# A change to a kernel

A Trainium2 kernel in raw Bass. Each change is traced through the code before it is run; then its result is given, and at the end why.

## The inputs

The reference program's inputs, by name, type and shape:

~~~text
L0_attn_x: float32 [4, 512, 128]
L0_attn_W_q: float32 [128, 128]
L0_attn_b_q: float32 [128]
L0_attn_W_k: float32 [128, 128]
L0_attn_b_k: float32 [128]
L0_attn_W_v: float32 [128, 128]
L0_attn_b_v: float32 [128]
L0_attn_W_o: float32 [128, 128]
L0_attn_b_o: float32 [128]
L0_ffn_ln1_g: float32 [128]
L0_ffn_ln1_b: float32 [128]
L0_ffn_ln2_g: float32 [128]
L0_ffn_ln2_b: float32 [128]
L0_ffn_wq: float32 [128, 128]
L0_ffn_bq: float32 [128]
L0_ffn_wk: float32 [128, 128]
L0_ffn_bk: float32 [128]
L0_ffn_wv: float32 [128, 128]
L0_ffn_bv: float32 [128]
L0_ffn_wo: float32 [128, 128]
L0_ffn_bo: float32 [128]
L0_ffn_gate_w: float32 [128, 8]
L0_ffn_gate_b: float32 [8]
L0_ffn_w1: float32 [8, 128, 512]
L0_ffn_b1: float32 [8, 512]
L0_ffn_w2: float32 [8, 512, 128]
L0_ffn_b2: float32 [8, 128]
L1_attn_w_in: float32 [384, 128]
L1_attn_b_in: float32 [384]
L1_attn_w_out: float32 [128, 128]
L1_attn_b_out: float32 [128]
L1_ffn_wi_w: float32 [512, 128]
L1_ffn_wo_w: float32 [128, 512]
L1_ffn_lora_As: float32 [8, 16, 128]
L1_ffn_lora_Bs: float32 [8, 512, 16]
L1_ffn_top_k_indices: int32 [2]
L1_ffn_top_k_values: float32 [2]
~~~

## The kernel

This version passes the check below. Parts that the changes do not touch are left out, as marked.

~~~python
from contextlib import ExitStack
import concourse.bass as bass
from concourse import mybir
F32 = mybir.dt.float32
BF16 = mybir.dt.bfloat16
I32 = mybir.dt.int32
U32 = mybir.dt.uint32
ALU = mybir.AluOpType
ACT = mybir.ActivationFunctionType
AX = mybir.AxisListType.X
P = 128
NB, S = 4, 512
TB = S // P
H, DH = 16, 8
HALF = P // 2
E, F = 8, 512
# ... lines 17 to 21 left out
MASKED = -1e30
NPROD = 6
MROWS = 3
QPART = [0, 0, 0, 1, 1, 2]
KPART = [0, 1, 2, 0, 1, 0]
ROWS = NPROD * DH + 13
STACKED = 2 * (NPROD - 1 + 4) * 16
NPT = 8
NQK = 3
VW = 41
TILES = 16
SLOTS = TILES + E - 1
AHEAD = 2
PAD_TILES = 6
PAD_AT = range(0, SLOTS, PAD_TILES)
ROW = P + 1
WE = 2 * F + FB + P
TWO_ONES = 1.0019378662109375
# ... lines 40 to 52 left out
    False: [[[(kb, 0, 0, S // 2)], [(kb, S // 2, S // 2, S)]] for kb in range(TB)],
    True: [[[(kb, kb * P, kb * P, (kb + 1) * P) for kb in (0, 1)], [(kb, kb * P, kb * P, (kb + 1) * P) for kb in (2, 3)]],
           [[(0, 0, P, 3 * P)], [(0, 2 * P, 3 * P, S), (2, 3 * P, 3 * P, S)]],
           [[(1, 0, 2 * P, 3 * P)], [(1, P, 3 * P, S)]]],
}
# ... lines 58 to 85 stand in the diff
        now = [x for x in due if x[0] <= upto]
        due = [x for x in due if x[0] > upto]
        out.extend(x[1:] for x in sorted(now, key=lambda x: x[0]))
    q = -LEAD
    lead = [(i / 8 - LEAD, i / 8 - LEAD + 1 / 8, None) for i in range(int(8 * LEAD))]
    body = [(Q + i / nstep[Q], Q + (i + 1) / nstep[Q], (Q, i)) for Q in range(len(quads)) for i in range(nstep[Q])]
    for begin, end, own in lead + body:
        while jobs and jobs[0][0] <= begin:
            out.append(jobs.pop(0)[1:])
        emit_due(slot)
        to = min(end + LEAD, len(quads))
        target = sum(nstep[:int(to)]) + (to - int(to)) * (nstep[int(to)] if to < len(quads) else 0)
        while done1 < len(pass1) and done1 + 1 <= target + 1e-6:
            n, g, c, t = pass1[done1]
            out.append(("p1", n, (g, c, t)))
            done1 += 1
            if (c, t) == (len(PASS1[causal_of[n]]) - 1, 1):
                out.append(("split", n, g))
                due.append((slot + M_LATER, "m", n, g))
        if own:
            Q, i = own
            n, g = quads[Q]
            out.append(("p2", n, (g, i // 2, i % 2)))
            if i % 2:
# ... lines 110 to 120 stand in the diff
            out.append(jobs.pop(0)[1:])
        emit_due(slot)
        slot += 1
    assert done1 == len(pass1)
    return out
def program(nc, d):
    with ExitStack() as ctx:
# ... lines 128 to 142 left out
        stats = sb("stats", [P, TILES, 6])
        mv = sb("mv", [P, TILES, 2])
        rstd = sb("rstd", [P, TILES])
# ... lines 146 to 148 left out
        hT = sb("hT", [P, S])
        q32 = sb("q32", [P, 2, S])
        parts = sb("parts", [P, 2, 3, S], BF16)
        qs = [sb(f"qs{i}", [P, H // 2, S], BF16) for i in range(NQK)]
        ks = [sb(f"ks{i}", [P, H // 2, S], BF16) for i in range(NQK)]
        va = [sb(f"va{i}", [P, TB, H, VW]) for i in range(2)]
        blockm = sb("blockm", [P, 2, 2, 2, 16])
# ... lines 156 to 168 left out
        onT = sb("onT", [P, S])
        upd = sb("upd", [P, TB, P])
        upd2 = onT[:, :].rearrange("p (i c) -> p i c", i=TB)
        identf = sb("identf", [P, P])
        identb = sb("identb", [P, P], BF16)
        mask_q = sb("mask_q", [P, 2, 2, P], BF16)
        mask_k = sb("mask_k", [P, 2, 2, P], BF16)
        eye = sb("eye", [P, TB, HALF], BF16)
# ... lines 177 to 191 left out
        pref_i = sb("pref_i", [P, TILES, E], I32)
        pref = sb("pref", [P, TILES, E])
# ... lines 194 to 196 left out
        earlier = sb("earlier", [P, P], BF16)
        onesb = sb("onesb", [P, P], BF16)
        count_i = sb("count_i", [P, SLOTS + AHEAD], I32)
        count = sb("count", [P, SLOTS + AHEAD])
        lower_e = sb("lower_e", [P, E, E])
# ... lines 202 to 227 left out
        numbers_t = sb("numbers_t", [P, TILES], U32)
        pad_row = sb("pad_row", [P, P])
        pad_number = sb("pad_number", [P, SLOTS], U32)
# ... lines 231 to 247 left out
        const_first = sem("const_first")
        const_done = sem("const_done")
        cleared = sem("cleared")
# ... lines 251 to 264 left out
        a_full = sem("a_full")
        a_free = sem("a_free")
        b_full = sem("b_full")
        b_free = sem("b_free")
        rem_done = [sem("q_rem_done"), sem("k_rem_done")]
        mid_cast = [sem("q_mid_cast"), sem("k_mid_cast")]
        lo_done = [sem("q_lo_done"), sem("k_lo_done")]
        qk_loaded = sem("qk_loaded")
# ... lines 273 to 299 left out
        expert_ready = sem("expert_ready")
        tile_down = sem("tile_down")
        y_ready = sem("y_ready")
        y_sent = [sem("y_sent0"), sem("y_sent1")]
# ... lines 304 to 310 stand in the diff
            dict(wq=wperm[:, 2, :], wk=wperm[:, 3, :], wv=wraw[:, 6, :], wo=wraw[:, 7, :], n=1,
                 g=ones_col[:, :], b=zero_col[:, :], causal=True, moe=False, nan_guard=False),
            dict(wq=wperm[:, 4, :], wk=wperm[:, 5, :], wv=wT[:, 2, :], wo=wT[:, 3, :], n=2,
                 g=ones_col[:, :], b=zero_col[:, :], causal=True, moe=False, nan_guard=True),
# ... lines 315 to 322 left out
        for kind, w in ORDER:
            phases.append((kind, w, dict(c)))
            if kind == "attn":
                c["attn"] += 1
            elif kind == "moe":
# ... lines 328 to 330 left out
                c["up"] += SLOTS * FB
                c["relu"] += SLOTS * FB
# ... lines 333 to 342 left out
        for kind, w, cnt in phases:
            if kind == "attn":
                for b in range(NB):
                    batch.append(dict(b=b, w=W[w], xd=cnt["xd"] + b, first=cnt["xd"] == 0, y=cnt["y"]))
        for n, N in enumerate(batch):
            N["moes"] = sum(M["w"]["moe"] for M in batch[:n])
            N["guards"] = sum(M["w"]["nan_guard"] for M in batch[:n])
        causal_of = [N["w"]["causal"] for N in batch]
        wl = []
        rest = [(experts[:, e, 0:F], d["L0_ffn_w1"][e]) for e in range(E)]
# ... lines 353 to 355 left out
        def projection_bias(c_, v_):
            o = v_.rearrange("(t s e) -> s e t", s=2, e=DH)
# ... lines 358 to 361 left out
        for j, n in enumerate(("L0_attn_W_q", "L0_attn_W_k", "L0_attn_W_v", "L0_attn_W_o")):
            rest.append(weight(4 + j, n))
        rest.append((wraw[:, 8:11, :], d["L1_attn_w_in"].rearrange("(a p) d -> p a d", p=P)))
        rest.append((wraw[:, 11, :], d["L1_attn_w_out"]))
        for c_, v_ in enumerate((d["L0_attn_b_q"], d["L0_attn_b_k"], b_in[0:P], b_in[P:2 * P])):
            rest += projection_bias(2 + c_, v_)
        for j, v_ in enumerate((d["L0_ffn_bv"], d["L0_attn_b_v"], b_in[2 * P:3 * P])):
            (rest if j else wl).append((bvb[:, j, :], v_.partition_broadcast(P)))
        for j, v_ in enumerate((d["L0_ffn_bo"], d["L0_attn_b_o"], d["L1_attn_b_out"])):
            (rest if j else wl).append((bob[:, j, :], v_.partition_broadcast(P)))
        for j, n in enumerate(("L0_ffn_ln1_g", "L0_ffn_ln1_b", "L0_ffn_ln2_g", "L0_ffn_ln2_b")):
            (rest if j > 1 else wl).append((gcol[:, j:j + 1], d[n].rearrange("(p o) -> p o", o=1)))
        rest += [
            *[(experts[:, e, F:2 * F].rearrange("p (a h) -> p a h", h=P),
               d["L0_ffn_w2"][e].rearrange("(a p) h -> p a h", p=P)) for e in range(E)],
# ... lines 377 to 379 left out
            (experts[:, :, 2 * F + FB:WE], d["L0_ffn_b2"].partition_broadcast(P)),
            (gw[:, :], d["L0_ffn_gate_w"]),
            (gbb[:, :], d["L0_ffn_gate_b"].partition_broadcast(P)),
            (tkv[:, :], d["L1_ffn_top_k_values"].partition_broadcast(P)),
# ... lines 384 to 389 stand in the diff
        A_JOBS, B_JOBS = ("p1", "v", "o", "out"), ("p2", "hT", "q", "k", "m", "onT")
        def number(plan):
            for ev in plan:
                name = ev[0]
                if name in A_JOBS:
                    at_a[ev] = ordinal["a"]
                    ordinal["a"] += 1
                if name in B_JOBS:
                    at_b[ev] = ordinal["b"]
# ... lines 399 to 408 left out
                elif name == "evac":
# ... lines 410 to 412 left out
            totals.append((ordinal["a"], ordinal["b"], len(at_evac)))
            plans.append(plan)
        for members in segments:
            number(segment(members, causal_of, len(rest) + 1 if members[0] == 0 else 0))
# ... lines 417 to 420 left out
        def wait(eng, s, n):
            if not isinstance(n, int) or n > 0:
                eng.wait_ge(s, n)
        def apart(eng, s, n):
            wait(eng, s, n)
            if not isinstance(n, int):
                eng.sem_inc(stood_apart, 1)
        known = {}
        def need(eng, s, n):
            key = (eng.engine, s.name)
            if n > known.get(key, 0):
                eng.wait_ge(s, n)
                known[key] = n
        block = ctx.enter_context(nc.Block())
        everything = (lntmp[:, :], rstd[:, :], rstd2[:, :], mv[:, :, 1], minus_half[:, :])
        def ln_pool(g, n, batches=1, first=0):
            lntmp, rstd, rstd2, var, minus_half = (t[:, TB * first:TB * (first + batches)] for t in everything)
# ... lines 438 to 441 left out
            g.tensor_tensor(rstd, lntmp, minus_half, ALU.pow).then_inc(ln_rstd, 1)
            apart(g, ln_rstd, n * 7 + 2)
            g.tensor_copy(rstd2, rstd).then_inc(ln_rstd, 7 * batches - 2)
        def ln_everything(v, cnt, src):
            n = cnt["ln"]
            v.wait_ge(ln_x, n)
            for half in range(2):
                for b in (2 * half, 2 * half + 1):
                    v.wait_ge(x_done, cnt["xd"] - NB + 1 + b)
                    for j in range(TB):
                        v.bn_stats(stats[:, b * TB + j, :], tile(src, b, j)).then_inc(ln_stat, 1)
                v.wait_ge(ln_stat, n * 8 + (2 * half + 1) * 8)
                for j in range(8 * half, 8 * half + 8):
                    v.bn_aggr(mv[:, j, :], stats[:, j, :]).then_inc(ln_stat, 1)
# ... lines 456 to 478 left out
        def final_p1(n, g):
            return "p1", n, (g, len(PASS1[causal_of[n]]) - 1, 1)
        def final_p2(n, g):
            return "p2", n, (g, len(PASS2[causal_of[n]]) - 1, 1)
# ... lines 483 to 486 left out
        def rstd_steps(n):
            return sum(7 if N["w"]["moe"] else 2 for N in batch[:n])
        def score_pieces(pe, pieces, diagonal, banks, stationary, moving, mask):
            ends = [None, None]
            for m_, (i, col, c0, c1) in enumerate(pieces):
# ... lines 492 to 495 left out
            for half in range(2 if diagonal else 0):
                for s in range(2):
                    blocks = banks[s].rearrange("p (i c) -> p i c", c=P)
                    ends[s] = pe.matmul(blocks[:, :, HALF * half:HALF * (half + 1)],
                                        mask[HALF * s:HALF * (s + 1), s, half, :], eye[HALF * s:HALF * (s + 1), :, :],
                                        start=False, stop=(half == 1), skip_group_check=True)
            return ends
        def attention_pe(pe, plan):
# ... lines 504 to 510 stand in the diff
                    ka = at_a[ev]
                    need(pe, a_free, ka - 1)
                if name in B_JOBS:
                    o = at_b[ev]
                    need(pe, b_free, o - 1 if name == "p2" else o - 2)
                if name == "hT":
                    need(pe, at_norm, n + 1)
                    for i in range(TB):
                        ins = pe.transpose(b_tiles(o)[:, i, :], lnx[:, i, :], identf[:, :])
                    ins.then_inc(b_full, 1)
                elif name in ("q", "k"):
                    need(pe, b_free, at_b[("hT", n, None)] + 1)
                    pe.matmul(b_bank(o), w["w" + name], hT[:, :], start=True, stop=True).then_inc(b_full, 1)
                elif name == "v":
                    need(pe, b_free, at_b[("hT", n, None)] + 1)
                    for i in range(TB):
                        ins = pe.matmul(a_tiles(ka)[:, i, :], hT[:, i * P:(i + 1) * P], w["wv"], start=True, stop=True)
                    ins.then_inc(a_full, 1)
                elif name == "p1":
                    g, c_, t = at
                    need(pe, qk_loaded, (n + 1) * STACKED)
                    if w["causal"]:
                        need(pe, const_done, NCONST)
                    rows = [slice(HALF * s, HALF * s + ROWS) for s in range(2)]
                    ends = score_pieces(pe, PASS1[w["causal"]][c_], w["causal"] and c_ == 0,
                                        [pair_of(ka)[:, s, :] for s in range(2)],
                                        [qs[n % NQK][rows[s], 2 * g + t, :] for s in range(2)],
                                        [ks[n % NQK][rows[s], 2 * g + t, :] for s in range(2)], mask_q)
                    ends[1].then_inc(a_full, 1)
                elif name == "m":
                    need(pe, m_parts, 4 * at_quad[(n, at)] + 4)
                    pe.transpose(b_bank(o)[0:48, 0:HALF].bitcast(BF16),
                                 mpart[:, :, :, :].rearrange("p s r c -> p (s r c)"), identb[:, :]).then_inc(b_full, 1)
                elif name == "p2":
                    g, c_, t = at
# ... lines 546 to 551 left out
                    for s in range(2):
                        ends[s].then_inc(b_full, 1)
                elif name == "pv":
                    g, c_, half = at
                    odd, pieces = g % 2, VALUES[w["causal"]][c_][half]
                    need(pe, a_free, at_a[("v", n, None)] + 1)
                    need(pe, b_free, at_b[("p2", n, (g, c_, 1))] + 2)
                    if not odd and c_ == 0 and half == 0:
                        need(pe, pv_free, at_evac[(n, g // 2)])
                    for m_, (kb, col, q0, q1) in enumerate(pieces):
                        begins = not odd and c_ == 0 and half == 0 and m_ == 0
                        ends_ = odd and ev == final_pv(n, g) and m_ == len(pieces) - 1
                        for j in range(4):
                            k_ = at_step[("p2", n, (g, c_, j // 2))] % NPT
                            from_ = S * (j % 2) + col
                            ins = pe.matmul(pv_bank[32 * j:32 * j + 32, q0:q1],
                                            va[n % 2][:, kb, 4 * g + j, 0 if odd else DH + 1:VW - DH - 1 if odd else VW],
                                            pt[:, k_, from_:from_ + q1 - q0], start=begins, stop=bool(ends_),
                                            skip_group_check=True)
                    ins.then_inc(pv_done, 1)
                elif name == "o":
                    need(pe, pv_free, at_evac[(n, at)] + 1)
                    for i in range(TB):
                        ins = pe.transpose(a_tiles(ka)[:, i, :], ot[:, i * P:(i + 1) * P], identf[:, :])
                    ins.then_inc(a_full, 1)
                elif name == "onT":
                    need(pe, a_free, at_a[("o", n, 1)] + 1)
                    for i in range(TB):
                        ins = pe.transpose(b_tiles(o)[:, i, :], on[:, i, :], identf[:, :])
                    ins.then_inc(b_full, 1)
                elif name == "out":
                    need(pe, b_free, at_b[("onT", n, None)] + 1)
                    for i in range(TB):
                        ins = pe.matmul(a_tiles(ka)[:, i, :], onT[:, i * P:(i + 1) * P], w["wo"], start=True, stop=True)
                    ins.then_inc(a_full, 1)
# ... lines 587 to 593 stand in the diff
                if name in B_JOBS:
                    o = at_b[ev]
                    need(a, b_full, o + 1)
                if name == "hT":
                    if n:
                        need(a, a_full, at_a[("v", n - 1, None)] + 1)
                    a.activation(hT[:, :], b_bank(o), ACT.Identity, bias=w["b"], scale=w["g"]).then_inc(b_free, 1)
                elif name in ("q", "k"):
# ... lines 602 to 604 left out
                    need(a, lo_done[c_], n)
                    a.activation(q32[:, c_, :], b_bank(o), ACT.Identity, bias=bcols[:, col:col + 1], scale=scale)
                    need(a, qk_loaded, n * STACKED)
                    a.activation(parts[:, c_, 0, :], b_bank(o), ACT.Identity, bias=bcols[:, col:col + 1],
                                 scale=scale).then_inc(b_free, 1)
                elif name in ("qmid", "kmid"):
                    c_ = 0 if name == "qmid" else 1
                    need(a, rem_done[c_], n + 1)
                    a.activation(parts[:, c_, 1, :], q32[:, c_, :], ACT.Copy).then_inc(mid_cast[c_], 1)
                elif name == "m":
                    need(a, m_loaded, 32 * at_m[(n, at)])
                    a.activation(mrow[:, :], b_bank(o)[0:48, 0:HALF].bitcast(BF16), ACT.Copy).then_inc(b_free, 1)
                elif name == "p2":
                    g, c_, t = at
                    k_ = at_step[ev]
                    if k_ >= NPT:
                        need(a, pv_done, pv_of_step[k_ - NPT] + 1)
                    width = max(col + q1 - q0 for _, col, q0, q1 in PASS2[w["causal"]][c_])
                    for s in range(2):
                        need(a, b_full, o + s + 1)
                        a.activation(pt[:, k_ % NPT, S * s:S * s + width], b_bank(o + s)[:, 0:width],
                                     ACT.Exp).then_inc(b_free, 1)
                elif name == "evac":
                    need(a, pv_done, at_pv[final_pv(n, 2 * at + 1)] + 1)
# ... lines 629 to 634 stand in the diff
                        need(a, guard_done, 2 * N["guards"])
                    a.activation(onT[:, :], b_bank(o), ACT.Copy).then_inc(b_free, 1)
        def first_weights(v):
            v.wait_ge(w_loaded, 16 * len(wl))
# ... lines 639 to 656 stand in the diff
                if name in A_JOBS:
                    ka = at_a[ev]
                    need(v, a_full, ka + 1)
                if name == "stats":
                    if N["first"]:
# ... lines 662 to 676 left out
                elif name == "norm":
                    need(v, at_rstd, rstd_steps(n + 1))
                    if n:
                        need(v, b_full, at_b[("hT", n - 1, None)] + 1)
                    r_ = a_rstd2 if w["moe"] else a_rstd
                    for j in range(TB):
                        ins = v.tensor_scalar(lnx[:, j, :], tile(x, N["b"], j), a_mv[:, j, 0:1], r_[:, j:j + 1],
                                              ALU.subtract, ALU.mult)
# ... lines 685 to 701 stand in the diff
                                    a_tiles(ka).rearrange("p i (h e) -> p i h e", e=DH),
                                    bvb[:, w["n"]:w["n"] + 1, :].rearrange("p o (h e) -> p o h e", e=DH)
                                    .broadcast_to([P, TB, H, DH]), ALU.add).then_inc(a_free, 1)
                elif name == "p1":
                    g, c_, t = at
                    need(v, m_parts, 4 * (at_quad[(n, g)] - 1))
                    if w["causal"]:
                        width = max(col + k1 - k0 for _, col, k0, k1 in PASS1[True][c_])
                        v.tensor_reduce(blockm[:, g % 2, :, t, PLACES[c_]],
                                        pair_of(ka)[:, :, 0:width].rearrange("p s (b c) -> p s b c", c=P), AX, ALU.max,
                                        negate=True).then_inc(a_free, 1)
                        if ev == final_p1(n, g):
                            need(v, a_free, ka + 1)
                            v.tensor_reduce(negm[:, g % 2].rearrange("p s t i -> p (s t i)"),
                                            blockm[:, g % 2].rearrange("p s t (i k) -> p (s t i) k", k=TB), AX,
# ... lines 717 to 720 left out
                elif name == "o":
                    if at == 0 and n:
                        need(v, b_full, at_b[("onT", n - 1, None)] + 1)
                    if at_evac[(n, at)]:
                        need(v, a_free, at_a[round_before(n, at)] + 1)
                    o4 = a_tiles(ka).rearrange("p i (j e) -> p (i j) e", e=32)
                    v.reciprocal(rc[:, :, :], o4[:, :, DH:2 * DH + 2:DH + 1]).then_inc(rc_done, 1)
                    v.wait_ge(rc_done, 2 * n + at + 1)
                    for odd in range(2):
                        g = 2 * at + odd
                        ins = v.tensor_tensor(on[:, :, 32 * g:32 * g + 32].rearrange("p i (j e) -> p i j e", e=DH),
                                              a_tiles(ka).rearrange("p i (j e) -> p i j e", e=32)
                                              [:, :, :, 9 * odd:9 * odd + DH],
                                              rc[:, :, odd:odd + 1].rearrange("p (i j) o -> p i j o", j=4)
                                              .broadcast_to([P, TB, 4, DH]), ALU.mult)
                    ins.then_inc(a_free, 1)
                elif name == "out":
                    if n:
                        need(v, x_done, batch[n - 1]["xd"] + 1)
                    bo = bob[:, w["n"]:w["n"] + 1, :].broadcast_to([P, TB, P])
                    v.tensor_tensor(upd[:, :, :], a_tiles(ka), bo, ALU.add).then_inc(a_free, 1)
                    if w["nan_guard"]:
                        need(v, a_free, ka + 1)
                        v.tensor_scalar(upd2[:, :, :], upd[:, :, :], 0.0, None, ALU.max).then_inc(guard_done, 1)
# ... lines 745 to 784 stand in the diff
                if name == "load":
                    continue
                N = batch[n]
                w = N["w"]
                if name == "rstd":
# ... lines 790 to 797 left out
                    if w["moe"]:
                        need(g_, at_rstd, first_step + 2)
                        g_.tensor_tensor(a_tmp[:, :], a_rstd[:, :], a_rstd[:, :], ALU.mult).then_inc(at_rstd, 1)
                        need(g_, at_rstd, first_step + 3)
                        g_.tensor_tensor(a_tmp[:, :], a_tmp[:, :], var, ALU.mult).then_inc(at_rstd, 1)
                        need(g_, at_rstd, first_step + 4)
                        g_.tensor_scalar(a_tmp[:, :], a_tmp[:, :], EPS, None, ALU.add).then_inc(at_rstd, 1)
                        need(g_, at_rstd, first_step + 5)
# ... lines 806 to 829 stand in the diff
                        need(g_, quad_max, at + 1 + 4 * sum(causal_of[:n]))
                    else:
                        need(g_, a_free, at_a[final_p1(n, at)] + 1)
                    if at_quad[(n, at)]:
                        need(g_, b_full, at_b[("m", n if at else n - 1, (at - 1) % 4)] + 1)
                    src = negm[:, at % 2].rearrange("p s t i -> p s (t i)")
                    rem_ = mrem[:, :, :, :].rearrange("p s t i -> p s (t i)")
                    g_.tensor_copy(mpart[:, :, 0, :], src).then_inc(m_parts, 1)
                    need(g_, m_parts, step + 1)
                    g_.tensor_tensor(rem_, src, mpart[:, :, 0, :], ALU.subtract).then_inc(m_parts, 1)
# ... lines 840 to 842 left out
                    g_.tensor_tensor(mpart[:, :, 2, :], rem_, mpart[:, :, 1, :], ALU.subtract).then_inc(m_parts, 1)
                elif name == "out":
                    if w["nan_guard"]:
                        need(g_, guard_done, 2 * N["guards"] + 2)
                    else:
                        need(g_, a_free, at_a[ev] + 1)
                    if w["moe"]:
                        need(g_, h_kept, TB * (N["moes"] + 1))
                    dst = tiles(res if w["moe"] else x, N["b"])
                    g_.tensor_tensor(dst, dst, upd[:, :, :], ALU.add).then_inc(x_done, 1)
        def attention_sync(sp, plan):
            for ev in plan:
                name, n, at = ev
                if name == "load":
                    if n < len(rest):
                        dst, src = rest[n]
                        sp.dma_start(dst, src, allow_slow_non_contiguous=True).then_inc(w_rest, 16)
# ... lines 860 to 893 stand in the diff
            sp.wait_ge(const_done, NCONST)
            for m in range(2):
                rows = d["sorted"][m].rearrange("(t p) c -> p t c", p=P)
                for t in PAD_AT:
                    some = rows[:, t:min(t + PAD_TILES, SLOTS), 0:P]
                    sp.dma_start(some, pad_row[:, :].rearrange("p (o c) -> p o c", o=1)
                                 .broadcast_to([P, some.shape[1], P])).then_inc(prefilled, 16)
                sp.dma_start(rows[:, :, P:ROW].bitcast(U32), pad_number[:, :].rearrange("p (a o) -> p a o", o=1),
                             allow_slow_non_contiguous=True).then_inc(prefilled, 16)
        def over_tiles(eng, tile_fn, before_loop=None):
# ... lines 904 to 907 left out
            with eng.Fori(0, (SLOTS - 3) // 4) as i:
                for r in range(3, 7):
                    tile_fn(i * 4 + r, r % 4, i * 2 + r // 2)
        def moe_pe(pe, cnt):
            m = cnt["moe"]
            need(pe, a_free, drained(cnt)[0])
            need(pe, b_free, drained(cnt)[1])
# ... lines 915 to 918 left out
            for b in range(NB):
                pe.wait_ge(hta_done, cnt["tr"] + b + 1)
                for i in range(TB):
                    j = b * TB + i
                    ins = pe.matmul(ps[:, 0, j * E:(j + 1) * E], hTa_moe[:, b, i * P:(i + 1) * P], gw[:, :],
# ... lines 924 to 926 left out
            pe.matmul(ps[:, 1, 0:TILES * E], earlier[:, :], ohb[:, :, :], start=True, stop=False, skip_group_check=True)
# ... lines 928 to 934 left out
            def one_tile(t, r, _):
                par = r % 2
                wait(pe, tile_in, t + m * SLOTS)
                pe.wait_ge(tile_copied, t + (m * (SLOTS + 1) + 1))
                pe.transpose(ps[:, 6, 0:P], xst[:, par, :], identf[:, :]).then_inc(tile_turned, 1)
                if not isinstance(t, int) or t > 0:
                    down_before(t, (r - 1) % 4)
                pe.wait_ge(tile_in, t + (m * SLOTS + 1))
                pe.wait_ge(expert_ready, t + (m * (SLOTS + AHEAD) + 1))
# ... lines 944 to 946 left out
            def down_before(t, r):
                par = r % 2
                wait(pe, y_ready, t + (m * SLOTS - 2 + ONE))
# ... lines 950 to 956 left out
        def moe_act(a, cnt):
# ... lines 958 to 968 left out
            def one_tile(t, r, _):
                par = r % 2
                a.wait_ge(tile_turned, t + (m * SLOTS + 1))
# ... lines 972 to 983 left out
        def stacking_order(v, j, src):
            v.tensor_copy(wperm[:, j, :].rearrange("p (s e t) -> p s e t", s=2, e=DH),
                          src.rearrange("p (t s e) -> p s e t", s=2, e=DH)).then_inc(set_dve, 1)
        def late_setup_dve(v, cnt):
            bn = 0
            def leave(dst, src=shared):
                nonlocal bn
                v.wait_ge(set_full, bn + 1)
                v.tensor_copy(dst, src).then_inc(set_empty, 1)
# ... lines 993 to 1030 left out
        def moe_dve(v, cnt):
# ... lines 1032 to 1070 left out
            v.tensor_tensor(owner_c[:, :, :], count[0:1, :].rearrange("p (t o) -> p t o", o=1)
# ... lines 1072 to 1074 left out
                            ALU.is_ge).then_inc(owner_step, 1)
# ... lines 1076 to 1086 left out
            def output_before(t, r, half):
                par = r % 2
                v.wait_ge(tile_down, t + (m * SLOTS + ONE))
                wait(v, y_sent[par], half * 16 + (m * ((SLOTS + 1 - par) // 2) * 16))
# ... lines 1091 to 1094 left out
            def one_tile(t, r, half):
                wait(v, y_ready, t + (m * SLOTS - 1 + ONE))
# ... lines 1097 to 1112 left out
        def moe_pool(g_, cnt):
# ... lines 1114 to 1116 left out
            g_.tensor_copy(lnall[:, :, P:ROW].bitcast(U32).rearrange("p a o -> p (a o)"),
                           numbers_t[:, :]).then_inc(numbered, 1)
# ... lines 1119 to 1130 left out
        def moe_sync(sp, cnt):
            m = cnt["moe"]
            if m == 0:
# ... lines 1134 to 1138 left out
                for kx in range(TOPK):
                    which = sp.value_load(idx[0:1, kx:kx + 1], min_val=0, max_val=E - 1)
# ... lines 1141 to 1147 left out
            sp.dma_start(xs[:, 4:SLOTS, :], rows[:, 4:SLOTS, :]).then_inc(xs_loaded[1], 16)
            for par in range(2):
                sp.wait_ge(y_sent[par], (m + 1) * ((SLOTS + 1 - par) // 2) * 16)
# ... lines 1151 to 1153 left out
        def ffn_pe(pe, cnt):
            need(pe, a_free, drained(cnt)[0])
            need(pe, b_free, drained(cnt)[1])
# ... lines 1157 to 1226 left out
        def _(sp):
            x_tiles = d["L0_attn_x"].rearrange("b (i p) d -> p (b i) d", p=P)
            sp.dma_start(x[:, 0:TB, :], x_tiles[:, 0:TB, :]).then_inc(x_loaded, 16)
            for dst, src in wl:
                sp.dma_start(dst, src, allow_slow_non_contiguous=True).then_inc(w_loaded, 16)
# ... lines 1232 to 1243 left out
            sp.wait_ge(qk_loaded, len(batch) * STACKED)
            sp.wait_ge(m_loaded, len(at_m) * 32)
        @block.gpsimd
        def _(g_):
            done = [0]
            for s in credited:
                g_.sem_inc(s, ONE)
            def const(ins):
                done[0] += 1
                ins.then_inc(const_first, 1)
            const(g_.memset(minus_half[:, :], -0.5))
            const(g_.memset(identf[:, :], 0.0))
            const(g_.memset(identb[:, :], 0.0))
            g_.wait_ge(const_first, done[0])
            const(g_.affine_select(out=identf[:, :], in_=identf[:, :], compare_op=ALU.not_equal, fill=1.0, base=0,
                                   pattern=[[-1, P]], channel_multiplier=1))
            const(g_.affine_select(out=identb[:, :], in_=identb[:, :], compare_op=ALU.not_equal, fill=1.0, base=0,
                                   pattern=[[-1, P]], channel_multiplier=1))
            const(g_.memset(ones_col[:, :], 1.0))
            const(g_.memset(zero_col[:, :], 0.0))
            const(zeros_between(g_, 0))
            assert done[0] == NFIRST
            g_.wait_ge(const_first, NFIRST)
            for kind, w, cnt in phases:
                if kind == "attn" and cnt["attn"] in segment_at:
                    attention_pool(g_, plans[segment_at[cnt["attn"]]])
                elif kind == "moe":
                    moe_pool(g_, cnt)
                elif kind == "ffn":
# ... lines 1273 to 1279 stand in the diff
                elif kind == "moe":
                    moe_dve(v, cnt)
                elif kind == "ffn":
                    ffn_dve(v, cnt)
        SET_DVE = 2 + 2
        @block.scalar
        def _(a):
            a.wait_ge(const_first, NFIRST)
# ... lines 1288 to 1298 left out
        def _(pe):
            pe.wait_ge(const_first, NFIRST)
# ... lines 1301 to 1331 left out
~~~

## The check

Each version is built for the chip and then run in the instruction-level simulator with its race detector on. The run must end, and the outputs must be finite and agree with the reference within bounds. A version can fail by a data race, a semaphore race, a deadlock, NaN or inf, wrong values, a read of memory that it has not written, or a refusal by the build. The simulator fills memory that was never written with NaN and refuses most reads of bytes that still belong to an earlier tile.

## Change 1, to the kernel above

~~~diff
--- before.py
+++ after.py
@@ -58,28 +58,42 @@
 PLACES = [slice(0, 16, 5), slice(11, 15), slice(7, 10, 2)]
 NEVER = 3e38
 LEAD = 2.0
-PREP = [("stats", 7.6), ("rstd", 7.55), ("norm", 7.1), ("hT", 6.9), ("q", 6.7), ("qrem", 6.65), ("k", 6.5),
+PREP = [("stats", 7.6), ("rstd", 7.55), ("norm", 7.1), ("keep", 7.0), ("hT", 6.9), ("q", 6.7), ("qrem", 6.65), ("k", 6.5),
         ("krem", 6.45), ("qmid", 6.3), ("kmid", 6.1), ("qlo", 6.05), ("klo", 5.9), ("v", 3.0)]
+HEAD = [("stats", 0), ("rstd", 0), ("norm", 0), ("hT", 0), ("q", 0), ("qrem", 0), ("k", 0), ("krem", 0), ("qmid", 0),
+        ("kmid", 0), ("qlo", 0), ("klo", 0), ("clear", 0), ("v", 0), ("keep", 0), ("stats", 1), ("rstd", 1), ("norm", 1),
+        ("keep", 1)]
+SECOND = [("hT", 1.9), ("q", 1.8), ("qrem", 1.75), ("k", 1.65), ("krem", 1.6), ("qmid", 1.5), ("kmid", 1.4), ("qlo", 1.35),
+          ("klo", 1.3)]
+SETUPS = [-0.95, -0.6, -0.3, 0.1, 1.1, 2.1]
 STACK = [(0, 0), (0, 1), (0, 2), (1, 0), (1, 3), (1, 5), (0, 3), (0, 4), (1, 1), (1, 4), (0, 5), (1, 2)]
 STACK_FROM, STACK_EVERY = 6.4, 0.25
 M_LATER = 4
 V_LATER = 2
 LOADS_FIRST, LOADS_FROM, LOADS_EVERY = 8, 3.1, 0.25
+LATE_INPUTS = 14.9
 def segment(batches, causal_of, loads):
     quads = [(n, g) for n in batches for g in range(4)]
     nstep = [2 * len(PASS1[causal_of[n]]) for n, _ in quads]
     pass1 = [(n, g, c, t) for n, g in quads for c in range(len(PASS1[causal_of[n]])) for t in range(2)]
     jobs = []
     for k, n in enumerate(batches):
-        for name, before in PREP:
-            at = [-100.0, -50.0][k] if k < 2 and name != "v" or k == 0 else 4 * k - before
-            jobs.append((at, name, n, None))
-        for i, which in enumerate(STACK):
-            at = STACK_EVERY * i
-            jobs.append((-100.0 if k == 0 else at - LEAD if k == 1 else 4 * k - STACK_FROM + at, "stack", n, which))
-    jobs += [(-200.0 if i < LOADS_FIRST else LOADS_FROM + (i - LOADS_FIRST) * LOADS_EVERY, "load", i, None)
-             for i in range(loads)]
+        if k == 0:
+            jobs += [(-100.0, name, batches[k_], None) for name, k_ in HEAD]
+            jobs += [(-50.0, "stack", n, which) for which in STACK]
+            continue
+        jobs += [(-before, name, n, None) for name, before in SECOND] if k == 1 else []
+        jobs += [(4 * k - before, name, n, None) for name, before in PREP if k > 1 or name == "v"]
+        begin = -1.75 if k == 1 else 4 * k - STACK_FROM
+        jobs += [(begin + STACK_EVERY * i, "stack", n, which) for i, which in enumerate(STACK)]
+    for i in range(loads):
+        at = -200.0 if i < LOADS_FIRST else LOADS_FROM + (i - LOADS_FIRST) * LOADS_EVERY
+        jobs.append((at if i < loads - 1 else LATE_INPUTS, "load", i, None))
     jobs.sort(key=lambda j: j[0])
+    if batches[0] == 0:
+        jobs += [(at, "setup", i, None) for i, at in enumerate(SETUPS)]
+    else:
+        jobs = [j for j in jobs if j[1] != "clear"]
     out, due, done1, slot = [], [], 0, 0
     def emit_due(upto):
         nonlocal due
@@ -110,11 +124,11 @@
                 for half in range(2):
                     due.append((slot + V_LATER + half, "pv", n, (g, i // 2, half)))
                 if i == nstep[Q] - 1 and g % 2:
-                    due.append((slot + V_LATER + 2, "evac", n, g // 2))
-                    due.append((slot + V_LATER + 4, "o", n, g // 2))
+                    due.append((slot + V_LATER + 1, "evac", n, g // 2))
+                    due.append((slot + V_LATER + 3, "o", n, g // 2))
                     if g == 3:
-                        due.append((slot + V_LATER + 6, "onT", n, None))
-                        due.append((slot + V_LATER + 8, "out", n, None))
+                        due.append((slot + V_LATER + 5, "onT", n, None))
+                        due.append((slot + V_LATER + 7, "out", n, None))
         slot += 1
     while due or jobs:
         while jobs:
@@ -304,7 +318,8 @@
         y_loaded = [sem(f"y_loaded{b}") for b in range(NB)]
         out_done = sem("out_done")
         stood_apart = sem("stood_apart")
-        NCONST = 18
+        SETUP_COUNTS = [2, 1, 1, 7, 4, 8]
+        NCONST = sum(SETUP_COUNTS)
         W = [
             dict(wq=wperm[:, 0, :], wk=wperm[:, 1, :], wv=wraw[:, 2, :], wo=wraw[:, 3, :], n=0,
                  g=gcol[:, 0:1], b=gcol[:, 1:2], causal=False, moe=True, nan_guard=False),
@@ -384,6 +399,7 @@
         ]
         segments = [[0, 1, 2, 3], [4, 5, 6, 7, 8, 9, 10, 11], [12, 13, 14, 15]]
         segment_at = {0: 0, 1: 1, 3: 2}
+        heads = [members[0] for members in segments]
         plans, at_a, at_b, at_step, at_pv, at_m, at_evac, at_quad, pv_of_step = [], {}, {}, {}, {}, {}, {}, {}, {}
         totals = []
         ordinal = dict(a=0, b=0)
@@ -504,7 +520,7 @@
             wait(pe, y_free, batch[plan[-1][1]]["y"])
             for ev in plan:
                 name, n, at = ev
-                if name == "load":
+                if name in ("load", "setup"):
                     continue
                 w = batch[n]["w"]
                 if name in A_JOBS:
@@ -587,7 +603,7 @@
         def attention_act(a, plan):
             for ev in plan:
                 name, n, at = ev
-                if name == "load":
+                if name in ("load", "setup"):
                     continue
                 N = batch[n]
                 w = N["w"]
@@ -629,6 +645,9 @@
                     if at_evac[(n, at)]:
                         need(a, a_full, at_a[round_before(n, at)] + 1)
                     a.activation(ot[:, :], pv_bank, ACT.Copy).then_inc(pv_free, 1)
+                elif name == "stack":
+                    if at[0] == 1 and n in heads:
+                        stack(a, n, at)
                 elif name == "onT":
                     if n:
                         need(a, a_full, at_a[("out", n - 1, None)] + 1)
@@ -639,18 +658,20 @@
             scale_biases(v, 0, 2)
             for j in range(2):
                 stacking_order(v, j, wraw[:, j, :])
-        def ones_below(v, i):
-            v.memset(ks[i][:, :, :].rearrange("p t c -> p (t c)").bitcast(F32), TWO_ONES).then_inc(cleared, 1)
-        def empty_values(v, i):
-            v.memset(va[i][:, :, :, :], 0.0).then_inc(cleared, 1)
+        def ones_below(eng, i):
+            return eng.memset(ks[i][:, :, :].rearrange("p t c -> p (t c)").bitcast(F32), TWO_ONES)
+        def empty_values(eng, i):
+            return eng.memset(va[i][:, :, :, :], 0.0)
+        def one_value(eng, i):
+            return eng.memset(va[i][:, :, :, 2 * DH + 1:2 * DH + 2], 1.0)
         def zeros_between(eng, i):
             return eng.memset(qs[i][:, :, :].rearrange("p t c -> p (t c)").bitcast(F32), 0.0)
-        CLEARED = NQK + NQK - 1 + 2 + 2 + 1
+        CLEARED = 5
         NFIRST = 8
         def attention_dve(v, plan):
             for ev in plan:
                 name, n, at = ev
-                if name == "load":
+                if name in ("load", "setup"):
                     continue
                 N = batch[n]
                 w = N["w"]
@@ -685,17 +706,18 @@
                     ins.then_inc(at_norm, 1)
                     if n == 0:
                         first_weights(v)
-                        for i in range(2):
-                            empty_values(v, i)
-                            v.wait_ge(cleared, 2 + 2 * i)
-                            v.memset(va[i][:, :, :, 2 * DH + 1:2 * DH + 2], 1.0).then_inc(cleared, 1)
-                        for i in range(1, NQK):
-                            zeros_between(v, i).then_inc(cleared, 1)
-                            ones_below(v, i)
-                        v.memset(blockm[:, :, :, :, :], NEVER).then_inc(cleared, 1)
+                        empty_values(v, 0).then_inc(cleared, 1)
+                        v.wait_ge(cleared, 2)
+                        one_value(v, 0).then_inc(cleared, 1)
+                elif name in ("krem", "klo") and n in heads:
+                    remainder(v, name, n)
+                elif name == "clear":
+                    zeros_between(v, 1).then_inc(cleared, 1)
+                    ones_below(v, 1).then_inc(cleared, 1)
                 elif name == "v":
                     if n == 0:
                         v.wait_ge(cleared, CLEARED)
+                    need(v, const_done, 2 if n else 0)
                     if n >= 2:
                         need(v, pv_done, at_pv[final_pv(n - 2, 3)] + 1)
                     v.tensor_tensor(va[n % 2][:, :, :, DH + 1:2 * DH + 1],
@@ -745,40 +767,64 @@
                         v.wait_ge(guard_done, 2 * N["guards"] + 1)
                         v.scalar_tensor_tensor(upd[:, :, :], upd[:, :, :], 0.0, upd2[:, :, :], ALU.min,
                                                ALU.add).then_inc(guard_done, 1)
-        def later_constants(g_):
-            done = [0]
+        def later_constants(g_, piece):
+            done = [sum(SETUP_COUNTS[:piece])]
             def const(ins):
                 done[0] += 1
                 ins.then_inc(const_done, 1)
-            const(g_.memset(earlier[:, :], 0.0))
-            const(g_.memset(lower_e[:, :, :], 0.0))
-            const(g_.memset(mask_q[:, :, :, :], 0.0))
-            const(g_.memset(mask_k[:, :, :, :], 0.0))
-            const(g_.iota(count_i[:, :], pattern=[[1, SLOTS + AHEAD]], base=0, channel_multiplier=0))
-            const(g_.iota(pref_i[:, :, :], pattern=[[0, TILES], [-1, E]], base=E, channel_multiplier=0))
-            g_.wait_ge(const_done, done[0])
-            const(g_.affine_select(out=earlier[:, :], in_=earlier[:, :], compare_op=ALU.is_ge, fill=1.0, base=0,
-                                   pattern=[[-1, P]], channel_multiplier=1))
-            const(g_.affine_select(out=lower_e[:, :, :], in_=lower_e[:, :, :], compare_op=ALU.is_ge, fill=1.0, base=0,
-                                   pattern=[[-1, E], [1, E]], channel_multiplier=0))
-            const(g_.affine_select(out=mask_q[:, :, :, :], in_=mask_q[:, :, :, :], compare_op=ALU.is_ge, fill=MASKED,
-                                   base=0, pattern=[[HALF, 2], [-HALF, 2], [1, P]], channel_multiplier=-1))
-            const(g_.affine_select(out=mask_k[:, :, :, :], in_=mask_k[:, :, :, :], compare_op=ALU.is_ge, fill=MASKED,
-                                   base=0, pattern=[[-HALF, 2], [HALF, 2], [-1, P]], channel_multiplier=1))
-            for s in range(2):
+            g_.wait_ge(const_done, done[0]) if piece else None
+            if piece == 0:
+                const(empty_values(g_, 1))
                 g_.wait_ge(const_done, done[0])
-                const(g_.tensor_copy(eye[HALF * s:HALF * (s + 1), :, :],
-                                     identf[HALF * s:HALF * (s + 1), HALF * s:HALF * (s + 1)]
-                                     .rearrange("p (o c) -> p o c", o=1).broadcast_to([HALF, TB, HALF])))
-            g_.wait_ge(const_done, done[0])
-            const(g_.memset(onesb[:, :], 1.0))
-            const(g_.memset(pad_row[:, :], 0.0))
-            const(g_.iota(pad_number[:, :], pattern=[[P, SLOTS]], base=TILES * P, channel_multiplier=1))
-            const(g_.iota(numbers_t[:, :], pattern=[[P, TILES]], base=0, channel_multiplier=1))
-            const(g_.tensor_copy(pref[:, :, :], pref_i[:, :, :]))
-            const(g_.tensor_copy(count[:, :], count_i[:, :]))
-            assert done[0] == NCONST
-            g_.wait_ge(const_done, NCONST)
+                const(one_value(g_, 1))
+            elif piece == 1:
+                const(zeros_between(g_, 2))
+            elif piece == 2:
+                const(ones_below(g_, 2))
+            elif piece == 3:
+                const(g_.memset(blockm[:, :, :, :, :], NEVER))
+                const(g_.memset(earlier[:, :], 0.0))
+                const(g_.memset(lower_e[:, :, :], 0.0))
+                const(g_.memset(mask_q[:, :, :, :], 0.0))
+                const(g_.memset(mask_k[:, :, :, :], 0.0))
+                const(g_.iota(count_i[:, :], pattern=[[1, SLOTS + AHEAD]], base=0, channel_multiplier=0))
+                const(g_.iota(pref_i[:, :, :], pattern=[[0, TILES], [-1, E]], base=E, channel_multiplier=0))
+            elif piece == 4:
+                const(g_.affine_select(out=earlier[:, :], in_=earlier[:, :], compare_op=ALU.is_ge, fill=1.0, base=0,
+                                       pattern=[[-1, P]], channel_multiplier=1))
+                const(g_.affine_select(out=lower_e[:, :, :], in_=lower_e[:, :, :], compare_op=ALU.is_ge, fill=1.0,
+                                       base=0, pattern=[[-1, E], [1, E]], channel_multiplier=0))
+                const(g_.affine_select(out=mask_q[:, :, :, :], in_=mask_q[:, :, :, :], compare_op=ALU.is_ge,
+                                       fill=MASKED, base=0, pattern=[[HALF, 2], [-HALF, 2], [1, P]],
+                                       channel_multiplier=-1))
+                const(g_.affine_select(out=mask_k[:, :, :, :], in_=mask_k[:, :, :, :], compare_op=ALU.is_ge,
+                                       fill=MASKED, base=0, pattern=[[-HALF, 2], [HALF, 2], [-1, P]],
+                                       channel_multiplier=1))
+            else:
+                for s in range(2):
+                    g_.wait_ge(const_done, done[0])
+                    const(g_.tensor_copy(eye[HALF * s:HALF * (s + 1), :, :],
+                                         identf[HALF * s:HALF * (s + 1), HALF * s:HALF * (s + 1)]
+                                         .rearrange("p (o c) -> p o c", o=1).broadcast_to([HALF, TB, HALF])))
+                g_.wait_ge(const_done, done[0])
+                const(g_.memset(onesb[:, :], 1.0))
+                const(g_.memset(pad_row[:, :], 0.0))
+                const(g_.iota(pad_number[:, :], pattern=[[P, SLOTS]], base=TILES * P, channel_multiplier=1))
+                const(g_.iota(numbers_t[:, :], pattern=[[P, TILES]], base=0, channel_multiplier=1))
+                const(g_.tensor_copy(pref[:, :, :], pref_i[:, :, :]))
+                const(g_.tensor_copy(count[:, :], count_i[:, :]))
+            assert done[0] == sum(SETUP_COUNTS[:piece + 1])
+        def remainder(eng, name, n):
+            c_ = 0 if name[0] == "q" else 1
+            if name[1:] == "rem":
+                need(eng, b_free, at_b[(name[0], n, None)] + 1)
+                eng.tensor_tensor(q32[:, c_, :], q32[:, c_, :], parts[:, c_, 0, :],
+                                  ALU.subtract).then_inc(rem_done[c_], 1)
+            else:
+                need(eng, rem_done[c_], n + 1)
+                need(eng, mid_cast[c_], n + 1)
+                eng.tensor_tensor(parts[:, c_, 2, :], q32[:, c_, :], parts[:, c_, 1, :],
+                                  ALU.subtract).then_inc(lo_done[c_], 1)
         def attention_pool(g_, plan):
             for ev in plan:
                 name, n, at = ev
@@ -806,24 +852,15 @@
                         g_.tensor_tensor(a_tmp[:, :], a_tmp[:, :], half, ALU.pow).then_inc(at_rstd, 1)
                         need(g_, at_rstd, first_step + 6)
                         g_.tensor_tensor(a_rstd2[:, :], a_tmp[:, :], a_rstd[:, :], ALU.mult).then_inc(at_rstd, 1)
-                elif name == "norm":
+                elif name == "keep":
                     if w["moe"]:
                         for j in range(TB):
                             g_.tensor_scalar(tile(res, N["b"], j), tile(x, N["b"], j), a_mv[:, j, 0:1],
                                              a_rstd[:, j:j + 1], ALU.subtract, ALU.mult).then_inc(h_kept, 1)
-                elif name in ("qrem", "krem"):
-                    c_ = 0 if name == "qrem" else 1
-                    need(g_, b_free, at_b[(name[0], n, None)] + 1)
-                    g_.tensor_tensor(q32[:, c_, :], q32[:, c_, :], parts[:, c_, 0, :],
-                                     ALU.subtract).then_inc(rem_done[c_], 1)
-                elif name in ("qlo", "klo"):
-                    c_ = 0 if name == "qlo" else 1
-                    need(g_, rem_done[c_], n + 1)
-                    need(g_, mid_cast[c_], n + 1)
-                    g_.tensor_tensor(parts[:, c_, 2, :], q32[:, c_, :], parts[:, c_, 1, :],
-                                     ALU.subtract).then_inc(lo_done[c_], 1)
-                    if (name, n) == ("klo", 1):
-                        later_constants(g_)
+                elif name == "setup":
+                    later_constants(g_, n)
+                elif name in ("qrem", "krem", "qlo", "klo") and not (name[0] == "k" and n in heads):
+                    remainder(g_, name, n)
                 elif name == "split":
                     step = 4 * at_quad[(n, at)]
                     if w["causal"]:
@@ -860,34 +897,37 @@
                     else:
                         late_inputs(sp)
                 elif name == "stack":
-                    c_, p_ = at
-                    part = (QPART, KPART)[c_][p_]
-                    if part == 0:
-                        need(sp, b_free, at_b[("qk"[c_], n, None)] + 1)
-                    else:
-                        need(sp, (mid_cast, lo_done)[part - 1][c_], n + 1)
-                    need(sp, const_first, NFIRST)
-                    need(sp, cleared, CLEARED if n else 1)
-                    if n >= NQK:
-                        need(sp, a_full, at_a[final_p1(n - NQK, 3)] + 1)
-                        need(sp, b_full, at_b[final_p2(n - NQK, 3)] + 2)
-                    stack(sp, (qs, ks)[c_][n % NQK], parts[:, c_, part, :], p_)
+                    if not (at[0] == 1 and n in heads):
+                        stack(sp, n, at)
                 elif name == "m":
                     need(sp, b_free, at_b[ev] + 1)
                     for s in range(2):
                         r0 = HALF * s + ROWS
                         sp.dma_start(qs[n % NQK][r0:r0 + MROWS, 2 * at:2 * at + 2, :],
                                      mrow[24 * s:24 * s + 24, :]).then_inc(m_loaded, 16)
-        def stack(sp, dst, src, p_):
+        def stack(eng, n, at):
+            c_, p_ = at
+            part = (QPART, KPART)[c_][p_]
+            if part == 0:
+                need(eng, b_free, at_b[("qk"[c_], n, None)] + 1)
+            else:
+                need(eng, (mid_cast, lo_done)[part - 1][c_], n + 1)
+            need(eng, const_first, NFIRST)
+            need(eng, cleared, CLEARED if n else 1)
+            need(eng, const_done, 4 if n > 1 else 0)
+            if n >= NQK:
+                need(eng, a_full, at_a[final_p1(n - NQK, 3)] + 1)
+                need(eng, b_full, at_b[final_p2(n - NQK, 3)] + 2)
+            dst, src = (qs, ks)[c_][n % NQK], parts[:, c_, part, :]
             if p_ < NPROD - 1:
-                sp.dma_start(dst[p_:P:DH, :, :], src).then_inc(qk_loaded, 16)
+                eng.dma_start(dst[p_:P:DH, :, :], src).then_inc(qk_loaded, 16)
                 return
             for s in range(2):
-                sp.dma_start(dst[HALF * s + p_:HALF * s + p_ + DH * (DH - 1):DH, :, :],
-                             src[HALF * s:HALF * (s + 1) - DH]).then_inc(qk_loaded, 16)
+                eng.dma_start(dst[HALF * s + p_:HALF * s + p_ + DH * (DH - 1):DH, :, :],
+                              src[HALF * s:HALF * (s + 1) - DH]).then_inc(qk_loaded, 16)
             for s in range(2):
-                sp.dma_start(dst[HALF * s + NPROD:HALF * s + NPROD + 1, :, :],
-                             src[HALF * (s + 1) - DH:HALF * (s + 1)]).then_inc(qk_loaded, 16)
+                eng.dma_start(dst[HALF * s + NPROD:HALF * s + NPROD + 1, :, :],
+                              src[HALF * (s + 1) - DH:HALF * (s + 1)]).then_inc(qk_loaded, 16)
         def late_inputs(sp):
             sp.dma_start(idx[:, :], d["L1_ffn_top_k_indices"].rearrange("(o k) -> o k", o=1))\
                 .then_inc(idx_loaded, 16)
@@ -1273,7 +1313,7 @@
                     ffn_pool(g_, cnt)
         @block.vector
         def _(v):
-            ones_below(v, 0)
+            ones_below(v, 0).then_inc(cleared, 1)
             for kind, w, cnt in phases:
                 if kind == "attn" and cnt["attn"] in segment_at:
                     attention_dve(v, plans[segment_at[cnt["attn"]]])
~~~

### Trace

1. Inventory, in diff order.
- Schedule tables: `PREP` gains "keep"; `HEAD`, `SECOND`, `SETUPS` and `LATE_INPUTS` are new. `segment` builds `jobs` differently, sorts, then appends six "setup" jobs or filters "clear".
- "evac", "o", "onT" and "out" each come one slot earlier.
- `SETUP_COUNTS` replaces `NCONST = 18`; `heads` lists the first batch of each segment.
- PE, ACT and DVE skip "setup". ACT issues the k "stack" DMAs of head batches (`ks`, `parts`, `qk_loaded`).
- Memsets of `va[1]`, `qs[2]`, `ks[2]` and `blockm` move to GpSimd and `const_done`. `CLEARED` becomes 5. DVE "v" gains a `const_done` wait.
- `later_constants` is cut into six pieces; `remainder` serves GpSimd and DVE (`q32`, `parts`, `rem_done`, `lo_done`).
- GpSimd "norm" becomes "keep"; "setup" calls a piece. `stack` takes an engine and carries a `const_done` wait of 4.
- The vector block increments `cleared` at the call of `ones_below(v, 0)`.

2. Counts on `cleared`. The vector block gives 1. In "norm" of batch 0, `empty_values(v, 0)` gives 2, `v.wait_ge(cleared, 2)` follows, and `one_value(v, 0)` gives 3. The "clear" job gives 4 and 5. That equals `CLEARED = 5`. In `HEAD`, "clear" stands before "v", so the DVE wait for 5 at batch 0 is met by earlier instructions of its own queue. Closed.

3. Counts on `const_done`. Piece 0: `empty_values`, then `one_value`, 2. Pieces 1 and 2: one each, 3 and 4. Piece 3: `blockm`, `earlier`, `lower_e`, two masks, two iotas, 7, total 11. Piece 4: four selects, 15. Piece 5: two `eye` copies and six others, 23. `NCONST` is 23 and every assert holds. Each piece starts with a wait for its predecessors' total, so thresholds 2 and 4 cannot be met by later increments. The operands are SBUF memsets, legal on GpSimd, which the Trainium skill bars only from PSUM ("PSUM — Partial Sum Buffer").

4. Does `qk_loaded`, now raised by DMAs of two queues, let PE through early? Each side has 5 plain DMAs plus 4, so 2 * 9 * 16 = 288 = `STACKED`. ACT waits `need(a, qk_loaded, n * STACKED)` before writing `parts` for batch n, and batch n's stacks wait for `b_free`, `mid_cast` or `lo_done`, which come after that. All 288 of batch n-1 land before any of batch n starts. No mixing is possible.

5. Remainders on two engines. For batch 0 DVE raises `rem_done[1]` and `lo_done[1]` to 1; for batch 1 GpSimd raises them to 2. ACT's k of batch 1 waits `lo_done[1] >= 1` and GpSimd's krem waits for its `b_free`, so the increments are ordered. DVE's klo waits `rem_done` for its own q32 write and `mid_cast` for ACT's. These waits order both operands.

6. The earlier "evac". The second "pv" half is due at slot + 3 and "evac" now also at slot + 3. `emit_due` sorts by slot only, stably, and "pv" was appended first. ACT also waits `pv_done` of `final_pv`. The order holds.

7. Where do the setup jobs land in the plan? The code runs `jobs.sort(key=lambda j: j[0])` and only afterwards `jobs += [(at, "setup", i, None) for i, at in enumerate(SETUPS)]`. Nothing sorts again. Emission reads only the front: `while jobs and jobs[0][0] <= begin: out.append(jobs.pop(0)[1:])`. The times -0.95 to 2.1 therefore do not place these jobs; they stand behind every sorted one. The last load of segment 0 has time `LATE_INPUTS`, 14.9, so the first setup leaves the list no earlier than the first step with begin >= 14.9. With 16 quads, that is in the last quads of batch 3.

8. Who needs `const_done` before then? For k = 1, "v" has time 4 - 3.0 = 1.0, so it is emitted at the first step with begin >= 1.0. There DVE executes `need(v, const_done, 2 if n else 0)` with n = 1. For n = 0 the threshold is 0 and `n > known.get(key, 0)` is false, so nothing waits. For n = 1 nothing has been recorded, and a real wait for 2 is issued. The printed increments of `const_done` are those of `later_constants`, called only at `elif name == "setup"` in `attention_pool`.

9. Can GpSimd reach its first "setup" while DVE stands at that wait? Its plan first has the splits of batches 0 to 3. The first split of batch 1 executes `need(g_, a_free, at_a[final_p1(n, at)] + 1)` with n = 1, at = 0 (batch 1 has `causal=False` if it runs with the first weight set, and `quad_max` in the causal case also follows DVE reductions). With `LEAD = 2.0`, p1 of quad 4 enters the plan when end + 2 passes 4, around Q = 2, after "v" at 1.0. DVE takes the plan in order, so its p1 reduction of (1, 0), which frees that A slot, lies behind the blocked "v". GpSimd waits for DVE, and DVE waits for `const_done >= 2` from GpSimd.

10. Can another party break the circle? ACT and PE skip "setup". SP only issues loads and stacks, and its stacks of batch 2 wait for `const_done >= 4` as well. The initial GpSimd constants go to `const_first`, a different semaphore. `a_free` could reach the threshold only through later A jobs, which DVE also drains. The circle is closed on any timing.

11. Remaining places. `blockm` is first used in causal p1; PE waits `const_done` for `NCONST` before those matmuls and DVE waits their `a_full`, so the memset is ordered. `ks[2]` and `qs[2]` are covered by the 4-wait at n > 1. Protection of `a_mv` between "keep" of batch 0 and "stats" of batch 1 rests on left-out DVE lines.

12. Weighing. Counts, operands and two-queue increments agree. The one fault found is that the setup pieces are appended after the sort, behind a load at 14.9, while DVE needs the first piece at 1.0. It is certain on every schedule and met in the first segment, before the MoE. The forecast is a hang with DVE at `const_done >= 2` and GpSimd at its split of batch 1.

Verdict before the run: it deadlocks (chance of passing: 4 in 100).

### Result

The version deadlocked.

~~~text
DeadlockException: Deadlock detected!
simulate(): machine quiescent with 45 timeline(s) still parked — deadlock:
  core 0 I-120: parked on SemWait { wait: SyncWait { sync_type: semaphore, id: 126, ant_name: Some("b_free"), wait_mode: sem_ge_imm, wait_value: Some(33), wait_reg: None }, receive_overhead_ns: 0 }
  core 0 I-2140: parked on SemWait { wait: SyncWait { sync_type: semaphore, id: 107, ant_name: Some("const_done"), wait_mode: sem_ge_imm, wait_value: Some(2), wait_reg: None }, receive_overhead_ns: 7 }
  core 0 I-4855: parked on SemWait { wait: SyncWait { sync_type: semaphore, id: 125, ant_name: Some("b_full"), wait_mode: sem_ge_imm, wait_value: Some(28), wait_reg: None }, receive_overhead_ns: 8 }
  core 0 I-7932: parked on SemWait { wait: SyncWait { sync_type: semaphore, id: 124, ant_name: Some("a_free"), wait_mode: sem_ge_imm, wait_value: Some(26), wait_reg: None }, receive_overhead_ns: 29 }
[cut]
~~~

## Trying a fix

Steps 7 to 10 found it. I-2140, parked on `const_done` at 2, is the DVE wait in "v" of batch 1; the setup jobs, appended after `jobs.sort`, leave piece 0 behind it. The owners of `b_free` 33, `b_full` 28 and `a_free` 26 are not named, and the message is cut. Sorting after the append places them.

~~~diff
--- before.py
+++ after.py
@@ -90,9 +90,9 @@
         at = -200.0 if i < LOADS_FIRST else LOADS_FROM + (i - LOADS_FIRST) * LOADS_EVERY
         jobs.append((at if i < loads - 1 else LATE_INPUTS, "load", i, None))
-    jobs.sort(key=lambda j: j[0])
     if batches[0] == 0:
         jobs += [(at, "setup", i, None) for i, at in enumerate(SETUPS)]
     else:
         jobs = [j for j in jobs if j[1] != "clear"]
+    jobs.sort(key=lambda j: j[0])
     out, due, done1, slot = [], [], 0, 0
     def emit_due(upto):
~~~

Piece 0 is now emitted near -0.95, before "v" of batch 1 at 1.0, and piece 2 near -0.3, before the stacks of batch 2 at 1.6. The stable sort keeps `HEAD` in order, and the six pieces keep theirs. The setup waits count only GpSimd's own increments. The remaining risk is a fault the hang hid: the final wait for `NCONST` on GpSimd is gone, and guards of `a_mv` are in left-out lines. Chance of passing: 84 in 100.

The patched version passed the check.

The run confirms that the patched order ends with values inside the bounds; it was not run on a chip. The patch cures the fault: it gives the times in `SETUPS` their effect and adds no wait. It gives up no part of the change, and the printed code shows no other list that is extended after its sort. The forecast's doubts about `NCONST` and `a_mv` rested partly on left-out lines, and no message arose there.

## Why change 1 failed

The deciding rule is in the code: each engine takes the plan in order, so the only producer of a count may not stand, directly or through a chain of other waits, behind the wait that needs that count. Before the change DVE filled `va[1]` itself, and of the setup semaphores "v" waited only for `cleared`, at batch 0. The Trainium skill ("Debugging Trainium Hangs") names unsatisfiable semaphore waits as a cause of hangs, so a chip would hang too; not run there.

The trace in hindsight. The trace's verdict was right. Step 7 decided it with the append after the sort, and step 8 with DVE's wait for 2.

Step 12 is false in "GpSimd at its split of batch 1", as is step 9's circle through that split. `qrem` of batch 2 has time 8 - 6.65 = 1.35, while the p1 jobs of quad 4 start only near 2. GpSimd meets `qrem` first, and its `b_free` wait fails because PE is stopped before that `q`. The circle still closes through DVE.

Step 10 is false in "SP only issues loads and stacks": SP also issues the "m" DMAs after a `b_free` wait. It raises no `const_done` either, so the circle stands.

Step 11 left the protection of `a_mv` to left-out lines. The patched version carries the same "keep" and "stats" order, and it passed the simulator, which settles nothing about a chip.

To carry over. When jobs carrying times are added to a list that is consumed from the front, check that the sort comes after the last append, or that what is appended later belongs at the end. Then compare the emitted place of each semaphore's only producer with the first wait on it in the other engines' plans.
